# A change to a kernel

A Trainium2 kernel in Tile for eight cores. Each change is traced through the code before it is run; then its result is given, and at the end why.

## The inputs

From the reference program:

~~~python
kernel_name = 'mk_adj_preln_d4_adj_r2_9ab509'
~~~

The reference program's inputs, by name, type and shape, before any split over the cores:

~~~text
x: bfloat16 [128, 128, 256]
adj: bfloat16 [128, 128, 128]
L0_gnn_W1: bfloat16 [512, 256]
L0_gnn_b1: bfloat16 [512]
L0_gnn_gamma: bfloat16 [512]
L0_gnn_beta: bfloat16 [512]
L0_gnn_W2: bfloat16 [256, 512]
L0_gnn_b2: bfloat16 [256]
L1_gnn_W: bfloat16 [256, 256]
L1_gnn_b: bfloat16 [256]
L2_gnn_w: bfloat16 [256, 256]
L2_gnn_a: bfloat16 [256]
L3_gnn_W1: bfloat16 [256, 256]
L3_gnn_b1: bfloat16 [256]
L3_gnn_W2: bfloat16 [256, 256]
L3_gnn_b2: bfloat16 [256]
L3_gnn_W3: bfloat16 [256, 256]
L3_gnn_b3: bfloat16 [256]
~~~

## The kernel

This version passes the check below.

~~~python
from concourse import mybir
import concourse.bass as bass
A = mybir.AluOpType
F = mybir.ActivationFunctionType
BF = mybir.dt.bfloat16
FP = mybir.dt.float32
G = 4
NB = 4
EPS = 1e-5
def input_shard_spec():
    return {
        "x": (("core_a", "core_b", "hbm"), None, None),
        "adj": (("core_a", "core_b", "hbm"), None, None),
    }
class K:
    def __init__(self, tc, ins, outs, cp, sb, ps):
        self.tc, self.ins, self.outs = tc, ins, outs
        self.nc = tc.nc
        self.cp, self.sb, self.ps = cp, sb, ps
        self.last = {}
        self.n = 0
    MERGE = {"l0h": "h", "l1h": "h", "l2h": "h", "l3h": "h", "l1t": "t", "l2t": "t", "l0aT": "aT", "l1aT": "aT",
             "l2aT": "aT", "l3aT": "aT", "XU": "XT", "s2_": "sup", "s3_": "sup"}
    BUFS = {"h": 4, "t": 2, "aT": 4, "XT": 3, "sup": 3, "adjn": 4, "xn": 4, "adjT": 4, "A1T": 4, "A2": 3, "xb": 2,
            "rT": 2, "sq": 2, "z": 2, "th": 2, "tt": 2, "uu": 2, "ee": 2, "AT": 3, "H": 2, "HT": 2, "dd": 2, "HD": 2,
            "x1": 2, "xh": 2, "x2": 3, "x3": 2, "xc": 2, "o": 3}
    def st(self, shape, dt, name, pool=None):
        if pool is not None:
            return pool.tile(shape, dt, name=name)
        base = name.rstrip("0123456789")
        base = {"x": name[:2], "s": name[:-1], "A1T": "A1T", "A": "A2", "rs": name[:-1]}.get(base, base)
        tag = self.MERGE.get(base, base)
        return self.sb.tile(shape, dt, name=name, tag=tag, bufs=self.BUFS.get(tag, 4))
    def pt(self, shape=(128, 512), dt=FP):
        self.n += 1
        t = self.ps.tile(list(shape), dt, name=f"p{self.n}", tag="bank")
        return t
    def mm(self, tile, out, lhsT, rhs, start=True, stop=True):
        i = self.nc.tensor.matmul(out, lhsT, rhs, start=start, stop=stop)
        self.chain(tile, i)
    def tr(self, tile, out, in_):
        i = self.nc.tensor.transpose(out, in_, self.ident[:])
        self.chain(tile, i)
    def chain(self, tile, i):
        prev = self.last.get(id(tile))
        if prev is not None:
            self.tc.add_manual_dep(
                i.ins, prev.ins.name,
                mybir.DependencyInfo(mybir.DependencyClass.NoSync, mybir.DependencyReason.DATA),
                reason="bank order")
        self.last[id(tile)] = i
        self.keep = getattr(self, "keep", [])
        self.keep.append(tile)
    def load_batch(self, b):
        nc = self.nc
        adjn = self.st([128, G, 128], BF, f"adjn{b}")
        nc.sync.dma_start(out=adjn[:], in_=self.ins["adj"][b * G:(b + 1) * G].rearrange("g c e -> c g e"))
        xn = self.st([128, G, 256], BF, f"xn{b}")
        nc.sync.dma_start(out=xn[:], in_=self.ins["x"][b * G:(b + 1) * G].rearrange("g c d -> c g d"))
        return adjn, xn
    def consts(self):
        nc, cp, ins = self.nc, self.cp, self.ins
        v, a, g = nc.vector, nc.scalar, nc.gpsimd
        st = lambda s, d, n: self.st(s, d, n, cp)
        q = nc.scalar
        w1n = st([128, 4, 256], BF, "w1n")
        q.dma_start(out=w1n[:], in_=ins["L0_gnn_W1"][:, :].rearrange("(k p) d -> p k d", p=128))
        rows = st([16, 128], BF, "rows")
        for nm, lo, n in (("L0_gnn_b1", 0, 4), ("L0_gnn_gamma", 4, 4), ("L0_gnn_beta", 8, 4), ("L3_gnn_b1", 12, 2), ("L3_gnn_b2", 14, 2)):
            q.dma_start(out=rows[lo:lo + n, :], in_=ins[nm][:].rearrange("(k p) -> k p", p=128))
        w2n = st([128, 2, 512], BF, "w2n")
        q.dma_start(out=w2n[:], in_=ins["L0_gnn_W2"][:, :].rearrange("(k p) d -> p k d", p=128))
        def bload(nm):
            t = st([128, 256], BF, nm + "b")
            q.dma_start(out=t[:], in_=ins[nm][:].partition_broadcast(128))
            return t
        self.b2b = bload("L0_gnn_b2")
        def wload(nm):
            t = st([128, 2, 256], BF, nm)
            q.dma_start(out=t[:], in_=ins[nm][:, :].rearrange("(k p) d -> p k d", p=128))
            return t
        self.W_1 = wload("L1_gnn_W")
        b4 = st([4, 256], BF, "b4")
        q.dma_start(out=b4[:], in_=ins["L1_gnn_b"][:].partition_broadcast(4))
        self.w_2 = wload("L2_gnn_w")
        ab = bload("L2_gnn_a")
        self.W3 = [wload(f"L3_gnn_W{i}") for i in (1, 2, 3)]
        self.b3b = bload("L3_gnn_b3")
        identf = st([128, 128], FP, "identf")
        g.memset(identf[:], 1.0)
        g.affine_select(out=identf[:], in_=identf[:], pattern=[[1, 128]], compare_op=A.is_equal, fill=0.0, base=0, channel_multiplier=-1)
        self.ident = st([128, 128], BF, "ident")
        v.tensor_copy(self.ident[:], identf[:])
        self.ident4 = st([128, G, 128], BF, "ident4")
        for i in range(G):
            v.tensor_copy(self.ident4[:, i, :], self.ident[:])
        self.ones = st([128, 128], BF, "ones")
        v.memset(self.ones[:], 1.0)
        self.mhalf = st([128, G], FP, "mhalf")
        g.memset(self.mhalf[:], -0.5)
        self.sel8 = st([8, G, 128], BF, "sel8")
        s2 = st([8, G], FP, "sel2")
        v.tensor_tensor(s2[:], identf[0:8, 0:4], identf[0:8, 4:8], A.add)
        for i in range(G):
            v.tensor_scalar(self.sel8[:, i, :], self.ones[0:8, :], s2[:, i:i + 1], None, A.mult)
        self.bsel = st([4, G, 256], BF, "bsel")
        for i in range(G):
            v.tensor_scalar(self.bsel[:, i, :], b4[:], identf[0:4, i:i + 1], None, A.mult)
        pr = self.pt([128, 16], BF)
        i = nc.tensor.transpose(pr[:], rows[:], self.ident[0:16, 0:16])
        self.chain(pr, i)
        self.cols = st([128, 16], FP, "cols")
        v.tensor_copy(self.cols[:], pr[:])
        cols = self.cols
        self.W1T = st([128, 2, 512], BF, "W1T")
        for dc in range(2):
            p = self.pt([128, 512], BF)
            for hc in range(4):
                self.tr(p, p[:, hc * 128:(hc + 1) * 128], w1n[:, hc, dc * 128:(dc + 1) * 128])
            a.activation(self.W1T[:, dc, :], p[:], F.Copy)
        W2T = st([128, 4, 256], BF, "W2T")
        for hp in range(2):
            p = self.pt([128, 2, 256], BF)
            for k in range(2):
                for oc in range(2):
                    hc = hp * 2 + k
                    self.tr(p, p[:, k, oc * 128:(oc + 1) * 128], w2n[:, oc, hc * 128:(hc + 1) * 128])
            a.activation(W2T[:, hp * 2:hp * 2 + 2, :], p[:], F.Copy)
        gb = st([128, 4, 128], BF, "gb")
        bb = st([128, 4, 128], BF, "bb")
        for hc in range(4):
            v.tensor_scalar(gb[:, hc, :], self.ones[:], cols[:, 4 + hc:5 + hc], 1.0 / 512, A.mult, A.mult)
            v.tensor_scalar(bb[:, hc, :], self.ones[:], cols[:, 8 + hc:9 + hc], None, A.mult)
        p = self.pt([128, 2, 256])
        for hc in range(4):
            self.mm(p, p[:, 0, :], gb[:, hc, :], W2T[:, hc, :], start=hc == 0, stop=hc == 3)
        for hc in range(4):
            self.mm(p, p[:, 1, :], bb[:, hc, :], W2T[:, hc, :], start=hc == 0, stop=hc == 3)
        cm = st([128, 256], FP, "cm")
        v.tensor_copy(cm[:], p[:, 0, :])
        self.v0 = st([128, 256], FP, "v0")
        v.tensor_copy(self.v0[:], p[:, 1, :])
        self.W2c = st([128, 4, 256], BF, "W2c")
        for hc in range(4):
            v.scalar_tensor_tensor(self.W2c[:, hc, :], W2T[:, hc, :], cols[:, 4 + hc:5 + hc], cm[:], A.mult, A.subtract)
        wac = st([128, 2], FP, "wac")
        scr = st([128, 256], BF, "wascr")
        for k in range(2):
            v.tensor_tensor_reduce(scr[:], self.w_2[:, k, :], ab[:], op0=A.mult, op1=A.add, scale=1.0, scalar=0.0, accum_out=wac[:, k:k + 1])
        hi = st([128, 2], BF, "wahi")
        lo = st([128, 2], FP, "walo")
        hif = st([128, 2], FP, "wahif")
        v.tensor_copy(hi[:], wac[:])
        v.tensor_copy(hif[:], hi[:])
        v.tensor_tensor(lo[:], wac[:], hif[:], A.subtract)
        p = self.pt([128, 2, 128])
        for k in range(2):
            dh = st([128, 2, 128], BF, f"wad{k}")
            v.tensor_scalar(dh[:, 0, :], self.ident[:], hif[:, k:k + 1], None, A.mult)
            v.tensor_scalar(dh[:, 1, :], self.ident[:], lo[:, k:k + 1], None, A.mult)
            self.mm(p, p[:, k, :], self.ones[:], dh[:, 0, :], start=True, stop=False)
            self.mm(p, p[:, k, :], self.ones[:], dh[:, 1, :], start=False, stop=True)
        self.wab = st([128, 256], FP, "wab")
        v.tensor_copy(self.wab[:], p[:].rearrange("p a b -> p (a b)"))
    def ln(self, b, tag, x, extra=None, on_act=False):
        nc = self.nc
        v, a, g = nc.vector, nc.scalar, nc.gpsimd
        s6 = self.st([128, G, 6], FP, f"{tag}s6{b}")
        mv = self.st([128, G, 2], FP, f"{tag}mv{b}")
        for i in range(G):
            v.bn_stats(s6[:, i, :], x[:, i, :])
            v.bn_aggr(mv[:, i, :], s6[:, i, :])
        ve = self.st([128, G], FP, f"{tag}ve{b}")
        v.tensor_scalar(ve[:], mv[:, :, 1], EPS, None, A.add)
        rs = self.st([128, G], FP, f"{tag}rs{b}")
        g.tensor_tensor(rs[:], ve[:], self.mhalf[:], A.pow)
        if extra is not None:
            rs2 = self.st([128, G], FP, f"{tag}rx{b}")
            g.tensor_tensor(rs2[:], rs[:], extra[:], A.mult)
            rs = rs2
        nm = self.st([128, G], FP, f"{tag}nm{b}")
        v.scalar_tensor_tensor(nm[:], mv[:, :, 0], -1.0, rs[:], A.mult, A.mult)
        h = self.st([128, G, 256], BF, f"{tag}h{b}")
        if on_act:
            for i in range(G):
                a.activation(h[:, i, :], x[:, i, :], F.Relu, bias=nm[:, i:i + 1], scale=rs[:, i:i + 1])
        else:
            t = self.st([128, G, 256], BF, f"{tag}t{b}")
            for i in range(G):
                v.tensor_scalar(t[:, i, :], x[:, i, :], rs[:, i:i + 1], nm[:, i:i + 1], A.mult, A.add)
            v.tensor_scalar(h[:], t[:], 0.0, None, A.max)
        return h
    def left(self, b, tag, h, adjm):
        a = self.nc.scalar
        aT = self.st([128, 2, G * 128], BF, f"{tag}aT{b}")
        for dc in range(2):
            p = self.pt([128, G, 128])
            for i in range(G):
                self.mm(p, p[:, i, :], h[:, i, dc * 128:(dc + 1) * 128], adjm[:, i, :])
            a.activation(aT[:, dc, :], p[:].rearrange("p g n -> p (g n)"), F.Copy)
        return aT
    def batch(self, b, adjn, xn):
        nc = self.nc
        v, a, g = nc.vector, nc.scalar, nc.gpsimd
        st, pt, mm = self.st, self.pt, self.mm
        one = self.ones[:, 0:1]
        p = pt([128, G, 128], BF)
        for i in range(G):
            self.tr(p, p[:, i, :], adjn[:, i, :])
        adjT = st([128, G, 128], BF, f"adjT{b}")
        a.activation(adjT[:], p[:], F.Copy)
        H = st([128, G, 128], BF, f"H{b}")
        v.tensor_scalar(H[:], adjn[:], 0.0, None, A.not_equal)
        HT = st([128, G, 128], BF, f"HT{b}")
        v.tensor_scalar(HT[:], adjT[:], 0.0, None, A.not_equal)
        A1T = st([128, G, 128], BF, f"A1T{b}")
        v.tensor_tensor(A1T[:], HT[:], self.ident4[:], A.max)
        p = pt([128, 16])
        for i in range(G):
            mm(p, p[:, i:i + 1], H[:, i, :], one)
            mm(p, p[:, 4 + i:5 + i], HT[:, i, :], adjT[:, i, 0:1])
            mm(p, p[:, 8 + i:9 + i], A1T[:, i, :], one)
            mm(p, p[:, 12 + i:13 + i], adjT[:, i, :], one)
        sst = st([128, 16], FP, f"sst{b}")
        v.tensor_copy(sst[:], p[:])
        rc = st([128, 8], FP, f"rc{b}")
        v.tensor_scalar(rc[:], sst[:, 0:8], 2e-38, None, A.max)
        rr = st([128, 8], FP, f"rr{b}")
        v.reciprocal(rr[:], rc[:])
        Dn = st([128, G], FP, f"Dn{b}")
        v.scalar_tensor_tensor(Dn[:], sst[:, 4:8], 0.0, rr[:, 4:8], A.is_gt, A.mult)
        dinv = st([128, G], FP, f"dinv{b}")
        g.tensor_tensor(dinv[:], sst[:, 8:12], self.mhalf[:], A.pow)
        sd = st([128, G], BF, f"sd{b}")
        g.tensor_tensor(sd[:], sst[:, 8:12], dinv[:], A.mult)
        dd = st([128, G, 128], BF, f"dd{b}")
        for i in range(G):
            v.tensor_scalar(dd[:, i, :], self.ident[:], Dn[:, i:i + 1], None, A.mult)
        p = pt([128, G, 128])
        for i in range(G):
            mm(p, p[:, i, :], H[:, i, :], dd[:, i, :])
        HD = st([128, G, 128], BF, f"HD{b}")
        for i in range(G):
            a.activation(HD[:, i, :], p[:, i, :], F.Copy, scale=rr[:, i:i + 1])
        p = pt([128, G, 128])
        for i in range(G):
            mm(p, p[:, i, :], HT[:, i, :], HD[:, i, :])
        A2 = st([128, G, 128], BF, f"A2{b}")
        a.activation(A2[:], p[:], F.Copy)
        p = pt([4, 128])
        mm(p, p[:], sd[:], self.ident[:])
        sdT = st([4, 128], BF, f"sdT{b}")
        v.tensor_copy(sdT[:], p[:])
        h = self.ln(b, "l0", xn, on_act=True)
        xh = st([128, G, 256], BF, f"xh{b}")
        xb = st([128, G, 256], BF, f"xb{b}")
        for i in range(G):
            g.tensor_tensor(xb[:, i, :], xn[:, i, :], self.b2b[:], A.add)
        g.tensor_tensor(xh[:], xb[:], h[:], A.add)
        aT = self.left(b, "l0", h, A2)
        rT = st([128, 4, 512], BF, f"rT{b}")
        sq = st([128, 4, 512], BF, f"sq{b}")
        for hc in range(4):
            p = pt()
            for dc in range(2):
                mm(p, p[:], self.W1T[:, dc, hc * 128:(hc + 1) * 128], aT[:, dc, :], start=dc == 0, stop=dc == 1)
            a.activation(rT[:, hc, :], p[:], F.Relu, bias=self.cols[:, hc:hc + 1])
            if hc % 2:
                v.tensor_tensor(sq[:, hc, :], rT[:, hc, :], rT[:, hc, :], A.mult)
            else:
                g.tensor_tensor(sq[:, hc, :], rT[:, hc, :], rT[:, hc, :], A.mult)
        pz = []
        for j in range(2):
            p = pt([128, 2, 256])
            for k in range(2):
                i = 2 * j + k
                for hc in range(4):
                    mm(p, p[:, k, :], rT[:, hc, i * 128:(i + 1) * 128], self.W2c[:, hc, :], start=hc == 0, stop=hc == 3)
            pz.append(p)
        ps = pt([128, 8])
        for i in range(G):
            for hc in range(4):
                mm(ps, ps[:, i:i + 1], rT[:, hc, i * 128:(i + 1) * 128], one, start=hc == 0, stop=hc == 3)
        for i in range(G):
            for hc in range(4):
                mm(ps, ps[:, 4 + i:5 + i], sq[:, hc, i * 128:(i + 1) * 128], one, start=hc == 0, stop=hc == 3)
        ms = st([128, 8], FP, f"ms{b}")
        v.tensor_scalar(ms[:], ps[:], 1.0 / 512, None, A.mult)
        m2 = st([128, G], FP, f"m2{b}")
        v.tensor_tensor(m2[:], ms[:, 0:4], ms[:, 0:4], A.mult)
        va = st([128, G], FP, f"va{b}")
        v.tensor_tensor(va[:], ms[:, 4:8], m2[:], A.subtract)
        vb = st([128, G], FP, f"vb{b}")
        v.tensor_scalar(vb[:], va[:], 0.0, EPS, A.max, A.add)
        rs2 = st([128, G], FP, f"rs2{b}")
        g.tensor_tensor(rs2[:], vb[:], self.mhalf[:], A.pow)
        z = st([128, G, 256], BF, f"z{b}")
        for i in range(G):
            v.scalar_tensor_tensor(z[:, i, :], pz[i // 2][:, i % 2, :], rs2[:, i:i + 1], self.v0[:], A.mult, A.add)
        x1 = st([128, G, 256], BF, f"x1{b}")
        for j in range(2):
            p = pt([128, 2, 256])
            for k in range(2):
                mm(p, p[:, k, :], A2[:, 2 * j + k, :], z[:, 2 * j + k, :])
            v.tensor_tensor(x1[:, 2 * j:2 * j + 2, :], p[:], xh[:, 2 * j:2 * j + 2, :], A.add)
        h = self.ln(b, "l1", x1, extra=dinv)
        aT = self.left(b, "l1", h, A1T)
        th = st([128, G, 256], BF, f"th{b}")
        x2 = st([128, G, 256], BF, f"x2{b}")
        for j in range(2):
            p = pt([128, 2, 256])
            for k in range(2):
                i = 2 * j + k
                mm(p, p[:, k, :], sdT[:], self.bsel[:, i, :], start=True, stop=False)
                for dc in range(2):
                    mm(p, p[:, k, :], aT[:, dc, i * 128:(i + 1) * 128], self.W_1[:, dc, :], start=False, stop=dc == 1)
                a.activation(th[:, i, :], p[:, k, :], F.Tanh, scale=dinv[:, i:i + 1])
            v.tensor_tensor(x2[:, 2 * j:2 * j + 2, :], x1[:, 2 * j:2 * j + 2, :], th[:, 2 * j:2 * j + 2, :], A.add)
        h = self.ln(b, "l2", x2)
        s4 = st([128, G], FP, f"s4{b}")
        for i in range(G):
            scr = st([128, 256], BF, f"scr{b}")
            v.tensor_tensor_reduce(scr[:], h[:, i, :], self.wab[:], op0=A.mult, op1=A.add, scale=1.0, scalar=0.0, accum_out=s4[:, i:i + 1])
        s8 = st([128, 8], BF, f"s8{b}")
        v.tensor_copy(s8[:, 0:4], s4[:])
        v.tensor_tensor(s8[:, 4:8], s4[:], s8[:, 0:4], A.subtract)
        p = pt([8, 128])
        mm(p, p[:], s8[:], self.ident[:])
        sT = st([8, 128], BF, f"sT{b}")
        v.tensor_copy(sT[:], p[:])
        p = pt([128, G, 128])
        for i in range(G):
            mm(p, p[:, i, :], self.sel8[:, i, :], sT[:], start=True, stop=False)
            mm(p, p[:, i, :], sT[:], self.sel8[:, i, :], start=False, stop=True)
        tt = st([128, G, 128], FP, f"tt{b}")
        a.activation(tt[:], p[:], F.Tanh, scale=0.125)
        uu = st([128, G, 128], FP, f"uu{b}")
        v.scalar_tensor_tensor(uu[:], tt[:], 0.1, tt[:], A.mult, A.max)
        ee = st([128, G, 128], BF, f"ee{b}")
        a.activation(ee[:], uu[:], F.Exp, scale=8.0)
        AT = st([128, G, 128], BF, f"AT{b}")
        v.tensor_tensor(AT[:], ee[:], adjT[:], A.mult)
        p = pt([128, G])
        for i in range(G):
            mm(p, p[:, i:i + 1], AT[:, i, :], one)
        r1 = st([128, G], FP, f"r1{b}")
        v.reciprocal(r1[:], p[:])
        ra = st([128, G], FP, f"ra{b}")
        v.tensor_tensor(ra[:], r1[:], sst[:, 12:16], A.mult)
        aT = self.left(b, "l2", h, AT)
        x3 = st([128, G, 256], BF, f"x3{b}")
        for j in range(2):
            p = pt([128, 2, 256])
            for k in range(2):
                i = 2 * j + k
                for dc in range(2):
                    mm(p, p[:, k, :], aT[:, dc, i * 128:(i + 1) * 128], self.w_2[:, dc, :], start=dc == 0, stop=dc == 1)
                v.scalar_tensor_tensor(x3[:, i, :], p[:, k, :], ra[:, i:i + 1], x2[:, i, :], A.mult, A.add)
        h = self.ln(b, "l3", x3, on_act=True)
        xc = st([128, G, 256], BF, f"xc{b}")
        for i in range(G):
            g.tensor_tensor(xc[:, i, :], x3[:, i, :], self.b3b[:], A.add)
        aT = self.left(b, "l3", h, adjT)
        XT = st([128, 2, G * 128], BF, f"XT{b}")
        for hc in range(2):
            p = pt()
            for dc in range(2):
                mm(p, p[:], self.W3[0][:, dc, hc * 128:(hc + 1) * 128], aT[:, dc, :], start=dc == 0, stop=dc == 1)
            a.activation(XT[:, hc, :], p[:], F.Relu, bias=self.cols[:, 12 + hc:13 + hc])
        sup = self.support(b, "s2", XT, self.W3[1])
        XT = st([128, 2, G * 128], BF, f"XU{b}")
        for hc in range(2):
            p = pt([128, G, 128])
            for i in range(G):
                mm(p, p[:, i, :], sup[:, i, hc * 128:(hc + 1) * 128], adjT[:, i, :])
            a.activation(XT[:, hc, :], p[:].rearrange("p g n -> p (g n)"), F.Relu, bias=self.cols[:, 14 + hc:15 + hc])
        sup = self.support(b, "s3", XT, self.W3[2])
        o = st([128, G, 256], BF, f"o{b}")
        for j in range(2):
            p = pt([128, 2, 256])
            for k in range(2):
                mm(p, p[:, k, :], adjT[:, 2 * j + k, :], sup[:, 2 * j + k, :])
            v.tensor_tensor(o[:, 2 * j:2 * j + 2, :], p[:], xc[:, 2 * j:2 * j + 2, :], A.add)
        return o
    def support(self, b, tag, XT, W):
        sup = self.st([128, G, 256], BF, f"{tag}_{b}")
        for j in range(2):
            p = self.pt([128, 2, 256])
            for k in range(2):
                i = 2 * j + k
                for hc in range(2):
                    self.mm(p, p[:, k, :], XT[:, hc, i * 128:(i + 1) * 128], W[:, hc, :], start=hc == 0, stop=hc == 1)
            self.nc.scalar.activation(sup[:, 2 * j:2 * j + 2, :], p[:], F.Copy)
        return sup
    def gather(self, b, o, ep):
        tc, nc = self.tc, self.nc
        every = ep.tile([128, 8, G * 256], BF, name=f"every{b}", tag="every", bufs=2)
        with tc.collective(replica_groups=[list(range(8))], shared_outs=[every[:]], sems=1) as cc:
            (recv,) = cc.sems
            inc = cc.remote_dma_broadcast_einops(every[:], o[:].rearrange("p g d -> p (g d)"), remote_sem=recv, repeat="R p f -> S p R f")
            cc.wait_inc(recv, inc, acquire=[every[:]])
        ov = self.outs[0][:, :, :].rearrange("(r q) c d -> c r q d", r=8)
        for r in range(8):
            nc.sync.dma_start(out=ov[:, r, b * G:(b + 1) * G, :], in_=every[:, r, :].rearrange("p (g d) -> p g d", g=G))
def kernel(tc, ins, outs):
    with (
        tc.sbuf_pool(name="cp", bufs=1) as cp,
        tc.sbuf_pool(name="io", bufs=1) as io,
        tc.sbuf_pool(name="sb", bufs=1) as sb,
        tc.tile_pool(name="ps", bufs=8, space=bass.MemoryType.PSUM) as ps,
    ):
        k = K(tc, ins, outs, cp, sb, ps)
        loads = [k.load_batch(0)]
        k.consts()
        loads += [k.load_batch(b) for b in range(1, NB)]
        for b in range(NB):
            o = k.batch(b, *loads[b])
            k.gather(b, o, io)
~~~

## The check

Each version is built for the chip and then run in the instruction-level simulator with its race detector on. The run must end, and the outputs must be finite and agree with the reference within bounds. A version can fail by a data race, a semaphore race, a deadlock, NaN or inf, wrong values, a read of memory that it has not written, or a refusal by the build. The simulator fills memory that was never written with NaN and refuses most reads of bytes that still belong to an earlier tile. Tile gives a tile its slot at its first write; tiles of one tag take their slots in the order in which the code first writes them, while other ready work may be reordered; a deadlock over slots is found when the kernel is built.

## Change 1, to the kernel above

~~~diff
--- before.py
+++ after.py
@@ -19,21 +19,19 @@
         self.cp, self.sb, self.ps = cp, sb, ps
         self.last = {}
         self.n = 0
-    MERGE = {"l0h": "h", "l1h": "h", "l2h": "h", "l3h": "h", "l1t": "t", "l2t": "t", "l0aT": "aT", "l1aT": "aT",
-             "l2aT": "aT", "l3aT": "aT", "XU": "XT", "s2_": "sup", "s3_": "sup"}
-    BUFS = {"h": 4, "t": 2, "aT": 4, "XT": 3, "sup": 3, "adjn": 4, "xn": 4, "adjT": 4, "A1T": 4, "A2": 3, "xb": 2,
-            "rT": 2, "sq": 2, "z": 2, "th": 2, "tt": 2, "uu": 2, "ee": 2, "AT": 3, "H": 2, "HT": 2, "dd": 2, "HD": 2,
-            "x1": 2, "xh": 2, "x2": 3, "x3": 2, "xc": 2, "o": 3}
+        self.cur = 3
+    RING = {"xn", "xb", "xh", "x1", "x2", "x3", "xc", "th", "z", "tt", "uu", "o", "l0h", "l1h", "l2h", "l3h",
+            "l1t", "l2t", "l0aT", "l1aT", "l2aT", "l3aT", "XT", "XU", "s2_", "s3_"}
     def st(self, shape, dt, name, pool=None):
         if pool is not None:
             return pool.tile(shape, dt, name=name)
-        base = name.rstrip("0123456789")
-        base = {"x": name[:2], "s": name[:-1], "A1T": "A1T", "A": "A2", "rs": name[:-1]}.get(base, base)
-        tag = self.MERGE.get(base, base)
-        return self.sb.tile(shape, dt, name=name, tag=tag, bufs=self.BUFS.get(tag, 4))
+        base, b = name[:-1], name[-1]
+        if base in self.RING:
+            return self.sb.tile(shape, dt, name=name, tag=f"ring{b}", bufs=8)
+        return self.sb.tile(shape, dt, name=name, tag=name)
     def pt(self, shape=(128, 512), dt=FP):
         self.n += 1
-        t = self.ps.tile(list(shape), dt, name=f"p{self.n}", tag="bank")
+        t = self.ps.tile(list(shape), dt, name=f"p{self.n}", tag=f"bank{self.cur}")
         return t
     def mm(self, tile, out, lhsT, rhs, start=True, stop=True):
         i = self.nc.tensor.matmul(out, lhsT, rhs, start=start, stop=stop)
@@ -58,18 +56,33 @@
         xn = self.st([128, G, 256], BF, f"xn{b}")
         nc.sync.dma_start(out=xn[:], in_=self.ins["x"][b * G:(b + 1) * G].rearrange("g c d -> c g d"))
         return adjn, xn
-    def consts(self):
+    def early(self):
+        nc, cp = self.nc, self.cp
+        v, g = nc.vector, nc.gpsimd
+        st = lambda s, d, n: self.st(s, d, n, cp)
+        identf = self.identf = st([128, 128], FP, "identf")
+        g.memset(identf[:], 1.0)
+        g.affine_select(out=identf[:], in_=identf[:], pattern=[[1, 128]], compare_op=A.is_equal, fill=0.0, base=0, channel_multiplier=-1)
+        self.ident = st([128, 128], BF, "ident")
+        v.tensor_copy(self.ident[:], identf[:])
+        self.ident4 = st([128, G, 128], BF, "ident4")
+        for i in range(G):
+            v.tensor_copy(self.ident4[:, i, :], self.ident[:])
+        self.ones = st([128, 128], BF, "ones")
+        v.memset(self.ones[:], 1.0)
+        self.mhalf = st([128, G], FP, "mhalf")
+        g.memset(self.mhalf[:], -0.5)
+    def load_consts(self):
         nc, cp, ins = self.nc, self.cp, self.ins
-        v, a, g = nc.vector, nc.scalar, nc.gpsimd
         st = lambda s, d, n: self.st(s, d, n, cp)
         q = nc.scalar
-        w1n = st([128, 4, 256], BF, "w1n")
-        q.dma_start(out=w1n[:], in_=ins["L0_gnn_W1"][:, :].rearrange("(k p) d -> p k d", p=128))
-        rows = st([16, 128], BF, "rows")
+        self.w1n = st([128, 4, 256], BF, "w1n")
+        q.dma_start(out=self.w1n[:], in_=ins["L0_gnn_W1"][:, :].rearrange("(k p) d -> p k d", p=128))
+        self.rows = st([16, 128], BF, "rows")
         for nm, lo, n in (("L0_gnn_b1", 0, 4), ("L0_gnn_gamma", 4, 4), ("L0_gnn_beta", 8, 4), ("L3_gnn_b1", 12, 2), ("L3_gnn_b2", 14, 2)):
-            q.dma_start(out=rows[lo:lo + n, :], in_=ins[nm][:].rearrange("(k p) -> k p", p=128))
-        w2n = st([128, 2, 512], BF, "w2n")
-        q.dma_start(out=w2n[:], in_=ins["L0_gnn_W2"][:, :].rearrange("(k p) d -> p k d", p=128))
+            q.dma_start(out=self.rows[lo:lo + n, :], in_=ins[nm][:].rearrange("(k p) -> k p", p=128))
+        self.w2n = st([128, 2, 512], BF, "w2n")
+        q.dma_start(out=self.w2n[:], in_=ins["L0_gnn_W2"][:, :].rearrange("(k p) d -> p k d", p=128))
         def bload(nm):
             t = st([128, 256], BF, nm + "b")
             q.dma_start(out=t[:], in_=ins[nm][:].partition_broadcast(128))
@@ -80,24 +93,18 @@
             q.dma_start(out=t[:], in_=ins[nm][:, :].rearrange("(k p) d -> p k d", p=128))
             return t
         self.W_1 = wload("L1_gnn_W")
-        b4 = st([4, 256], BF, "b4")
-        q.dma_start(out=b4[:], in_=ins["L1_gnn_b"][:].partition_broadcast(4))
+        self.b4 = st([4, 256], BF, "b4")
+        q.dma_start(out=self.b4[:], in_=ins["L1_gnn_b"][:].partition_broadcast(4))
         self.w_2 = wload("L2_gnn_w")
-        ab = bload("L2_gnn_a")
+        self.ab = bload("L2_gnn_a")
         self.W3 = [wload(f"L3_gnn_W{i}") for i in (1, 2, 3)]
         self.b3b = bload("L3_gnn_b3")
-        identf = st([128, 128], FP, "identf")
-        g.memset(identf[:], 1.0)
-        g.affine_select(out=identf[:], in_=identf[:], pattern=[[1, 128]], compare_op=A.is_equal, fill=0.0, base=0, channel_multiplier=-1)
-        self.ident = st([128, 128], BF, "ident")
-        v.tensor_copy(self.ident[:], identf[:])
-        self.ident4 = st([128, G, 128], BF, "ident4")
-        for i in range(G):
-            v.tensor_copy(self.ident4[:, i, :], self.ident[:])
-        self.ones = st([128, 128], BF, "ones")
-        v.memset(self.ones[:], 1.0)
-        self.mhalf = st([128, G], FP, "mhalf")
-        g.memset(self.mhalf[:], -0.5)
+    def consts(self):
+        nc, cp, ins = self.nc, self.cp, self.ins
+        v, a, g = nc.vector, nc.scalar, nc.gpsimd
+        st = lambda s, d, n: self.st(s, d, n, cp)
+        w1n, w2n, rows, b4, ab = self.w1n, self.w2n, self.rows, self.b4, self.ab
+        identf = self.identf
         self.sel8 = st([8, G, 128], BF, "sel8")
         s2 = st([8, G], FP, "sel2")
         v.tensor_tensor(s2[:], identf[0:8, 0:4], identf[0:8, 4:8], A.add)
@@ -203,6 +210,7 @@
         nc = self.nc
         v, a, g = nc.vector, nc.scalar, nc.gpsimd
         st, pt, mm = self.st, self.pt, self.mm
+        self.cur = b
         one = self.ones[:, 0:1]
         p = pt([128, G, 128], BF)
         for i in range(G):
@@ -252,6 +260,7 @@
         sdT = st([4, 128], BF, f"sdT{b}")
         v.tensor_copy(sdT[:], p[:])
         h = self.ln(b, "l0", xn, on_act=True)
+        yield
         xh = st([128, G, 256], BF, f"xh{b}")
         xb = st([128, G, 256], BF, f"xb{b}")
         for i in range(G):
@@ -381,7 +390,7 @@
             for k in range(2):
                 mm(p, p[:, k, :], adjT[:, 2 * j + k, :], sup[:, 2 * j + k, :])
             v.tensor_tensor(o[:, 2 * j:2 * j + 2, :], p[:], xc[:, 2 * j:2 * j + 2, :], A.add)
-        return o
+        self.gather(b, o, self.io)
     def support(self, b, tag, XT, W):
         sup = self.st([128, G, 256], BF, f"{tag}_{b}")
         for j in range(2):
@@ -407,12 +416,17 @@
         tc.sbuf_pool(name="cp", bufs=1) as cp,
         tc.sbuf_pool(name="io", bufs=1) as io,
         tc.sbuf_pool(name="sb", bufs=1) as sb,
-        tc.tile_pool(name="ps", bufs=8, space=bass.MemoryType.PSUM) as ps,
+        tc.tile_pool(name="ps", bufs=2, space=bass.MemoryType.PSUM) as ps,
     ):
         k = K(tc, ins, outs, cp, sb, ps)
+        k.io = io
+        k.early()
         loads = [k.load_batch(0)]
+        k.load_consts()
+        loads += [k.load_batch(b) for b in range(1, NB)]
+        bt = [k.batch(b, *loads[b]) for b in range(NB)]
+        next(bt[0])
         k.consts()
-        loads += [k.load_batch(b) for b in range(1, NB)]
         for b in range(NB):
-            o = k.batch(b, *loads[b])
-            k.gather(b, o, io)
+            for _ in bt[b]:
+                pass
~~~

### Trace

1. The diff, hunk by hunk.
- `MERGE`/`BUFS` are replaced by `RING`. Ring names share tag `ring{b}` with `bufs=8`; every other `sb` name becomes its own tag with the pool's `bufs=1`.
- `pt` uses tag `bank{self.cur}`, and `self.cur = 3` is the start value.
- `consts` is split into `early` (identity, ones, mhalf), `load_consts` (DMAs) and `consts` (compute); locals become `self.` names.
- `batch` sets `self.cur = b`, becomes a generator with one `yield` after the first `ln`, and calls `self.gather(b, o, self.io)` at its end.
- The PSUM pool goes from `bufs=8` on one tag to `bufs=2` on each of the tags `bank0` to `bank3`.
- The driver runs `next(bt[0])`, then `k.consts()`, then drains each generator in turn.

2. New names. Who writes `w1n`, `w2n`, `rows`, `b4`, `ab` and `identf` before `consts` reads them? `load_consts` issues DMAs into the first five, and `early` writes `identf`; both are called before `consts`. `rows` has lo/n pairs 0–3, 4–7, 8–11, 12–13 and 14–15, so all 16 rows are filled. The first part of batch 0 reads `ident`, `ident4`, `ones` and `mhalf`, all from `early`. `b2b`, `W1T`, `W2c`, `cols` and `v0` are first read after the `yield`, and `consts` is called before batch 0 resumes. Closed.

3. Generator order. `k.batch(...)` executes nothing until `next`, so `self.cur` is still 3 when the list is built. `next(bt[0])` sets it to 0, `consts` then allocates from `bank0`, and batch 0 resumes with 0. Draining `bt[1]` sets 1, and so on to 3. No batch runs under another batch's bank tag. `self.io` is set before any drain. Closed.

4. Tag names. With `name[:-1]`, `s2_0` gives `s2_` and `XU0` gives `XU`, both in `RING`; `rs20` and `l0s60` stay private. The four `scr{b}` tiles of one batch share one slot and are used strictly one after another on VectorE. Ring shapes: [128,4,256] BF, [128,2,512] BF and [128,4,128] FP are all 2048 bytes per partition, so slot sizes agree.

5. Can the ring of 8 block? First writes in code order: xn 1, l0h 2, xb 3, xh 4, l0aT 5, z 6, x1 7, l1t 8, l1h 9, l1aT 10, th 11, x2 12, l2t 13, l2h 14, tt 15, uu 16, l2aT 17, x3 18, l3h 19, xc 20, l3aT 21, XT 22, s2 23, XU 24, s3 25, o 26. It is enough that each tile n finds tile n−8 finished.
- l1h against xn, last read by `xb`: done.
- x2 against xh, last read at x1: done.
- tt (15) against x1, last read by x2: done.
- xc (20) against x2, last read at x3: done.
- XT (22) against l2h, last read in `left` of l2: done.
- o (26) against x3, last read by xc: done.
In each case the last reader does not depend on the waiting tile. The ring closes.

6. SBUF space, with small tiles rounded to 32 bytes.
- Per batch: ring 8 × 2048 = 16384; ten tiles of 1024 (adjn, adjT, H, HT, A1T, dd, HD, A2, ee, AT) = 10240; rT and sq 8192; scr 512; sdT and sT 512; other small tiles 512; four `ln` sets 928. Sum 37280, and four batches give 149120.
- `cp`: w1n, rows, w2n 4352; three broadcast biases 1536; five weights 5120; b4 and identf 1024; ident, ident4, ones, mhalf 1568; sel8, sel2, bsel, cols 3168; W1T and W2T 4096; gb, bb, cm, v0 4096; W2c 2048; wac, wascr, hi, lo, hif 640; wad0, wad1, wab 2048. Sum 29696.
- `io`: 2 × 16384 = 32768.
Total 211584. The Trainium skill's SBUF page gives about 208 KiB usable. It fits with about 1,200 bytes to spare, on this rounding; a coarser rounding could exceed it. This stays a small risk of a refusal.

7. PSUM total. Four tags × 2 slots = 8 tiles, each padded to one bank; the Trainium skill's PSUM page gives 8 banks of 2 KiB per partition. It fits exactly.

8. Can two slots per tag serve every stretch of `batch`? Up to the `yield`, each `p` is evacuated without needing a later PSUM tile: adjT copy, `sst`, HD, A2, sdT. In `consts`, likewise: the `cm`/`v0` tile is copied out by VectorE alone. `left` uses two tiles, each with its own ScalarE copy. The `rT` loop uses four tiles in turn, each read only by its `Relu`. These close.

9. The `pz` stretch. The lines are `for j in range(2): p = pt([128, 2, 256])` … `pz.append(p)`, then `ps = pt([128, 8])`. Batch 0 runs on `bank0`. pz[0] takes one slot at its first matmul once an `rT` tile is released, and pz[1] takes the other. Both are read only by `v.scalar_tensor_tensor(z[:, i, :], pz[i // 2][:, i % 2, :], rs2[:, i:i + 1], ...)`.
The first matmul into `ps` then needs a third slot of tag `bank0`. Can either pz tile be released before it? The release of pz[0] waits for z at i = 0 and 1, which read `rs2`. `rs2` comes from `vb`, from `va`, from `ms`, and `ms` is `v.tensor_scalar(ms[:], ps[:], ...)`. So `ps` waits for pz[0], pz[0] waits for z, z waits for `rs2`, and `rs2` waits for `ps`.

10. Could reordering give `ps` a slot first? Tiles of one tag are first written in code order, and both pz tiles precede `ps`. Banks of `bank1` to `bank3` belong to other tags and cannot be lent. The old pool had 8 slots on one tag, so three live tiles fitted. The cycle has no exit and is met in batch 0 on every schedule.

11. Remaining places. The `x1`, `th`, `x3` and `o` loops keep at most two tiles, each with its own evacuation. `gather` keeps its `every` tag and `bufs=2`, and is called once per batch in the same order. Nothing further there.

12. Weighing. The slot cycle of pz[0], pz[1] and `ps` on two slots is certain and is found while the kernel is built. The thin SBUF margin is only a possible refusal and ranks below it. The forecast is a deadlock over PSUM slots.

Verdict before the run: it deadlocks (chance of passing: 3 in 100).

### Result

The version deadlocked.

~~~text
concourse.bass_interp.DeadlockException: Deadlock detected!
Tile p21_406 (needed by I-407, InstMatmult from kernel.py::37) is waiting for a slot of tag 'bank0' of pool 'ps' (bufs=2); all of that tag's slots are held by p19_388, p20_397.
Tile p60_875 (needed by I-876, InstMatmult from kernel.py::37) is waiting for a slot of tag 'bank1' of pool 'ps' (bufs=2); all of that tag's slots are held by p58_857, p59_866.
Tile p99_1343 (needed by I-1344, InstMatmult from kernel.py::37) is waiting for a slot of tag 'bank2' of pool 'ps' (bufs=2); all of that tag's slots are held by p97_1325, p98_1334.
Tile p138_1811 (needed by I-1812, InstMatmult from kernel.py::37) is waiting for a slot of tag 'bank3' of pool 'ps' (bufs=2); all of that tag's slots are held by p136_1793, p137_1802.
If the tiles on a line above must be live at the same time, raise bufs= for their tag or give some of them another tag.
Core 0, ins I-408, InstMatmult from kernel.py::37 deadlocked waiting for instruction I-407, InstMatmult from kernel.py::37 to start in instruction I-408
Core 0, ins I-409, InstMatmult from kernel.py::37 deadlocked waiting for instruction I-408, InstMatmult from kernel.py::37 to start in instruction I-409
~~~

## Trying a fix

Step 9 found this: p21 on `bank0` is `ps`; p19 and p20 are the pz pair, repeated on `bank1` to `bank3`. Eight banks are full, so `bufs` cannot rise. The statistics must be computed and read into `ms` before the first pz tile takes a slot.

~~~diff
--- before.py
+++ after.py
@@ -279,4 +279,13 @@
             else:
                 g.tensor_tensor(sq[:, hc, :], rT[:, hc, :], rT[:, hc, :], A.mult)
+        ps = pt([128, 8])
+        for i in range(G):
+            for hc in range(4):
+                mm(ps, ps[:, i:i + 1], rT[:, hc, i * 128:(i + 1) * 128], one, start=hc == 0, stop=hc == 3)
+        for i in range(G):
+            for hc in range(4):
+                mm(ps, ps[:, 4 + i:5 + i], sq[:, hc, i * 128:(i + 1) * 128], one, start=hc == 0, stop=hc == 3)
+        ms = st([128, 8], FP, f"ms{b}")
+        v.tensor_scalar(ms[:], ps[:], 1.0 / 512, None, A.mult)
         pz = []
         for j in range(2):
@@ -287,13 +296,4 @@
                     mm(p, p[:, k, :], rT[:, hc, i * 128:(i + 1) * 128], self.W2c[:, hc, :], start=hc == 0, stop=hc == 3)
             pz.append(p)
-        ps = pt([128, 8])
-        for i in range(G):
-            for hc in range(4):
-                mm(ps, ps[:, i:i + 1], rT[:, hc, i * 128:(i + 1) * 128], one, start=hc == 0, stop=hc == 3)
-        for i in range(G):
-            for hc in range(4):
-                mm(ps, ps[:, 4 + i:5 + i], sq[:, hc, i * 128:(i + 1) * 128], one, start=hc == 0, stop=hc == 3)
-        ms = st([128, 8], FP, f"ms{b}")
-        v.tensor_scalar(ms[:], ps[:], 1.0 / 512, None, A.mult)
         m2 = st([128, G], FP, f"m2{b}")
         v.tensor_tensor(m2[:], ms[:, 0:4], ms[:, 0:4], A.mult)
~~~

`ps` reads only `rT`, `sq` and `ones`, and `ms` releases it without any pz tile. The two pz tiles then fill both slots, and `z` releases them because `rs2` no longer waits for a bank. No tile or byte is added. The remaining risks are the SBUF margin of about 1,200 bytes and a later fault hidden by this deadlock; both weigh less than the closed cycle. Chance of passing: 86 in 100.

The patched version passed the check.

The patched version passes, so the reordering cures the slot cycle; it was not run on a chip. The try's "must be computed and read into `ms` before the first pz tile takes a slot" is too strict: on this tag it is enough that `ps` is first written before the second pz tile, since pz[0] leaves one slot free. In the patched order the second pz tile's matmuls wait until `ms` has released `ps`. Every batch runs the mended lines, and the code shows no other place to mend.

## Why change 1 failed

Tiles that must be live together may not exceed `bufs` of their tag. The rule comes from the check's slot rules and from the message, which offers a higher `bufs=` or another tag as ways out. Before the change, one tag `bank` with eight slots protected these lines: it held both pz tiles and `ps` at once, so the order in which they were first written did not matter.

On a chip. The build stops while the instructions are being ordered, so no program exists and nothing reaches a chip.

The trace in hindsight. The forecast was right. Steps 9 and 10 decided it: three tiles of one tag live together on two slots, with first writes in code order.

The message lists stuck tiles on all four tags, so the cycle that step 10 places in batch 0 is met in every batch.

Step 5 is right in "In each case the last reader does not depend on the waiting tile. The ring closes.", but it writes out only six of the eighteen reuses. The patched version keeps the ring and passes, so under the check the ring closes, the SBUF total left open in step 6 fits, and the generator order holds. The pass does not confirm the about 1,200 bytes to spare: step 6's 32-byte rounding is stated nowhere in the printed code or message.

To carry over. When a tag gets fewer slots, as when a shared PSUM tag is split into smaller per-batch tags, count for each stretch the tiles that must be live together, following every reader's operands back to see whether one of them needs a later tile of the same tag.
